# A change to a kernel

A Trainium2 kernel in raw Bass. Each change is traced through the code before it is run; then its result is given, and at the end why.

## The inputs

From the reference program:

~~~python
kernel_name = 'mk_prb_d1_jaxref_r4_e74d09'
~~~

The reference program's inputs, by name, type and shape:

~~~text
L0_attn_x: float32 [4, 2048, 256]
L0_attn_Wq: float32 [256, 256]
L0_attn_bq: float32 [256]
L0_attn_Wk: float32 [256, 256]
L0_attn_bk: float32 [256]
L0_attn_Wv: float32 [256, 256]
L0_attn_bv: float32 [256]
L0_attn_Wo: float32 [256, 256]
L0_attn_bo: float32 [256]
L0_ffn_k0: bool [512, 1024]
L0_ffn_k1: bool [1024, 1024]
L0_ffn_k2: bool [1024, 256]
L0_ffn_s0: float32 []
L0_ffn_s1: float32 []
L0_ffn_s2: float32 []
~~~

## The kernel

This version passes the check below. Parts that the changes do not touch are left out, as marked.

~~~python
from contextlib import ExitStack
import numpy as np
import concourse.bass as bass
from concourse import mybir
ALU = mybir.AluOpType
ACT = mybir.ActivationFunctionType
AX = mybir.AxisListType
F32 = mybir.dt.float32
F32R = mybir.dt.float32r
BF16 = mybir.dt.bfloat16
U8 = mybir.dt.uint8
I32 = mybir.dt.int32
P = 128
B, N, D, H = 4, 2048, 256, 16
DH = D // H
T = B * N
G = B * H
F = 1024
C = 512
NC = T // C
CB = N // C
TT = C // P
DT = D // P
FT = F // P
KT = N // P
PARTS = 3
AUG = 6 * DH
ROWS = AUG + PARTS
EPS = 1e-5
SCALE = 1.0 / float(np.sqrt(np.float32(D)))
SAFE = 40.0
THETA = 10000.0
HEADS = 4
PASSES = G // HEADS
STEPS = HEADS * KT
PBUF = 4
BANKS = 3
FFN_FROM = 2
PIECES = 4
ACT_TURN = 25
SPLIT_AT = 44
SUMS = 2 * FT
GROUPS = SUMS + TT
# ... lines 44 to 49 left out
    size = {n: max(m for k, m, _ in tasks if k == n) + 1 for n, _, _ in tasks}
# ... lines 51 to 62 left out
TURNS, ENDS, ORDER = zip(*(turns(p) for p in (False, True)))
def groups_before(i, projects):
    return (GROUPS + TT) * i - CB * TT if projects else GROUPS * i
def ahead(b, r, n):
    return (b, r + n) if r + n < CB else (b + 1, r + n - CB)
def exists(last_batch, r, n):
    return not last_batch or r + n < CB
def prepare(nc, a, w, scratch):
    ctx = ExitStack()
    with ctx:
        def sb(name, shape, dt):
            return ctx.enter_context(nc.sbuf_tensor(name, shape, dt))
        def sem(name):
            return ctx.enter_context(nc.semaphore(name))
# ... lines 77 to 90 left out
        wqk = sb("wqk", [P, 2, DT, D], F32)
        wv = sb("wv", [P, DT, D], F32)
        bqk = sb("bqk", [P, 2, DT], F32)
        bv = sb("bv", [P, D], F32)
        ident = sb("ident", [P, P], F32)
        per_head_f = sb("per_head_f", [P, 32], F32)
        per_head = sb("per_head", [P, 32], BF16)
        qk = sb("qk", [P, 4, C], F32)
        swapped = sb("swapped", [P, 2, C], F32)
        by_cos = sb("by_cos", [P, 2, C], F32)
# ... lines 101 to 105 left out
        v_sb = sb("v_sb", [P, 2, H, TT, DH], F32)
        k0 = sb("k0", [P, 2 * DT, F], U8)
        k1 = sb("k1", [P, FT, F], U8)
        k2 = sb("k2", [P, FT, D], U8)
        d0 = sb("d0", [P, DT, F], BF16)
        s_in = sb("s_in", [P, 3], F32)
        sign = sb("sign", [P, 3], F32)
        size = sb("size", [P, 3], F32)
        sign2 = sb("sign2", [P, 3], F32)
        sign_n = sb("sign_n", [P, 3], F32)
        scale01 = sb("scale01", [P, 1], F32)
# ... lines 117 to 125 left out
        ps_t = ctx.enter_context(nc.psum_tensor("ps_t", [P, DT, C], F32))
        ps_p = ctx.enter_context(nc.psum_tensor("ps_p", [P, 2, C], F32))
        ps_v = ctx.enter_context(nc.psum_tensor("ps_v", [P, TT, D], F32))
        ps_n = ctx.enter_context(nc.psum_tensor("ps_n", [P, 2, C], F32))
        chunk_loaded = [sem(f"chunk_loaded{u}") for u in range(2)]
        ident_loaded = sem("ident_loaded")
        weights_loaded = sem("weights_loaded")
        tables_loaded = sem("tables_loaded")
        ffn_loaded = sem("ffn_loaded")
# ... lines 135 to 142 left out
        signs_ready = sem("signs_ready")
        d0_ready = sem("d0_ready")
# ... lines 145 to 151 left out
        v_done = sem("v_done")
        norm_done = sem("norm_done")
        v_ready = sem("v_ready")
        v_stored = [sem(f"v_stored{u}") for u in range(2)]
        swap_begun = sem("swap_begun")
        swap_done = sem("swap_done")
        turn_step = sem("turn_step")
        turn_done = sem("turn_done")
        split_step = sem("split_step")
        parts_ready = sem("parts_ready")
# ... lines 162 to 178 left out
        def _(sp):
            sp.dma_start(ident[:], a["ident"]).then_inc(ident_loaded, 16)
            for n, name in enumerate(("Wq", "Wk")):
                sp.dma_start(wqk[:, n], a[name].rearrange("(k p) n -> p k n", p=P)).then_inc(weights_loaded, 16)
            for n, name in enumerate(("bq", "bk")):
                sp.dma_start(bqk[:, n], a[name].rearrange("(m p) -> p m", p=P), allow_slow_non_contiguous=True).then_inc(weights_loaded, 16)
            sp.dma_start(per_head_f[:], a["per_head"]).then_inc(weights_loaded, 16)
            sp.dma_start(wv[:], a["Wv"].rearrange("(k p) n -> p k n", p=P)).then_inc(weights_loaded, 16)
            sp.dma_start(bv[:], a["bv"].rearrange("(o n) -> o n", o=1).broadcast_to([P, D])).then_inc(weights_loaded, 16)
            sp.dma_start(cos[:], a["cos"]).then_inc(tables_loaded, 16)
            sp.dma_start(sin[:], a["sin"]).then_inc(tables_loaded, 16)
            for n, name in enumerate(("s0", "s1", "s2")):
                sp.dma_start(s_in[:, n:n + 1], a[name].broadcast_to([P, 1])).then_inc(ffn_loaded, 16)
            sp.dma_start(k0[:], a["k0"].rearrange("(k p) n -> p k n", p=P)).then_inc(ffn_loaded, 16)
            sp.dma_start(k1[:], a["k1"].rearrange("(k p) n -> p k n", p=P)).then_inc(ffn_loaded, 16)
            sp.dma_start(k2[:], a["k2"].rearrange("(k p) n -> p k n", p=P)).then_inc(ffn_loaded, 16)
            sp.wait_ge(consts_ready, 1)
            sp.dma_start(scratch["shift"][1:PARTS].rearrange("a g n -> (a g) n"), zero[:]).then_inc(fill_stored, 16)
            sp.sem_inc(xnT_stored[0], 16)
            sp.sem_inc(xnT_stored[1], 16)
            for u in range(2):
                sp.sem_inc(v_stored[u], 16)
                sp.sem_inc(parts_stored[u], 16)
            with sp.Fori(0, B) as b:
                for r in range(CB):
                    u = r % 2
                    sp.wait_ge(xnT_ready, 4 * b + (r + 1))
                    sp.dma_start(xnT_out[4 * b + r], xnT[:, u]).then_inc(xnT_stored[u], 16)
                    for j in range(4):
                        sp.wait_ge(parts_ready, 16 * b + (4 * r + j + 3))
                        sp.dma_start((q_out if j < DT else k_out)[b, j % DT, r], parts[:, j % 2]).then_inc(parts_stored[j % 2], 16)
                    sp.dma_start(v_out[b, r], v_sb[:, u].rearrange("p h t d -> p h (t d)")).then_inc(v_stored[u], 16)
            sp.wait_ge(fill_ready, 2)
            sp.dma_start(scratch["shift"][0], fill[:]).then_inc(fill_stored, 16)
            sp.wait_ge(fill_stored, 32)
            for u in range(2):
                sp.wait_ge(xnT_stored[u], 16 * (NC // 2 + 1))
                sp.wait_ge(v_stored[u], 16 * (NC // 2 + 1))
                sp.wait_ge(parts_stored[u], 16 * (2 * NC + 1))
        @block.scalar
        def _(act):
            for u in range(2):
                act.dma_start(x_chunk[:, u], x_c[0, u]).then_inc(chunk_loaded[u], 16)
            def deviation(n, u):
                act.wait_ge(var_ready, n + 1)
                nc.scalar.activation(std[:, u], var[:, u], ACT.Sqrt, bias=eps[:, 0:1], scale=1.0 / D).then_inc(std_ready, 1)
            def normalise(b, r):
                u = r % 2
                act.wait_ge(ln_ready, 4 * b + (r + 1))
                act.wait_ge(xn_used, 4 * b + (r + 1))
                for t in range(TT):
                    last = nc.scalar.activation(xn[:, u, t], x_chunk[:, u, t], ACT.Identity,
                                                bias=shift_ln[:, u, t:t + 1], scale=rstd[:, u, t:t + 1])
                last.then_inc(xn_ready, 1)
            def load_x(b, r, then):
                u = r % 2
                act.wait_ge(xn_ready, 4 * b + (r + 1))
                act.dma_start(x_chunk[:, u], x_c[then[0], then[1]]).then_inc(chunk_loaded[u], 16)
            def transposed(b, r):
                u = r % 2
                act.wait_ge(xn_used, 4 * b + (r + 3))
                act.wait_ge(xnT_stored[u], 32 * b + 16 * (r // 2 + 1))
                nc.scalar.activation(xnT[:, u].rearrange("p k n -> p (k n)"), ps_t[:].rearrange("p k n -> p (k n)"),
                                     ACT.Copy).then_inc(xnT_ready, 1)
            act.sem_inc(xn_used, 2)
            act.sem_inc(square_ready, 2)
            deviation(0, 0)
            normalise(0, 0)
            load_x(0, 0, (0, 2))
            deviation(1, 1)
            transposed(0, 0)
            def batch(b, last_batch):
                for r in range(CB):
                    act.wait_ge(weights_loaded, 16 * 7)
                    for j in range(4):
                        if j == 2 and exists(last_batch, r, 1):
                            normalise(*ahead(b, r, 1))
                            if exists(last_batch, r, 3):
                                load_x(*ahead(b, r, 1), ahead(b, r, 3))
                        bias = bqk[:, j // DT, j % DT:j % DT + 1]
                        act.wait_ge(proj_ready, 16 * b + (4 * r + j + 1))
                        act.wait_ge(turn_done, 16 * b + (4 * r + j + 1))
                        nc.scalar.activation(qk[:, j], ps_p[:, j % 2], ACT.Identity, bias=bias).then_inc(qk_ready, 1)
                        if j == 0:
                            act.wait_ge(norm_done, 4 * b + (r + 1))
                        nc.scalar.activation(square[:, j], ps_p[:, j % 2], ACT.Square, bias=bias).then_inc(square_ready, 1)
                    if exists(last_batch, r, 1):
                        transposed(*ahead(b, r, 1))
                    if exists(last_batch, r, 2):
                        deviation(4 * b + (r + 2), r % 2)
                    if last_batch:
                        part = slice(r * FT // CB, (r + 1) * FT // CB)
                        if r < DT:
                            nc.scalar.activation(w["w0"][:, r], d0[:, r], ACT.Copy, scale=sign[:, 0:1])
                        nc.scalar.activation(w["w1"][:, part].rearrange("p k n -> p (k n)"), k1[:, part].rearrange("p k n -> p (k n)"),
                                             ACT.Identity, bias=sign_n[:, 1:2], scale=sign2[:, 1:2])
                        nc.scalar.activation(w["w2"][:, part].rearrange("p k n -> p (k n)"), k2[:, part].rearrange("p k n -> p (k n)"),
                                             ACT.Identity, bias=minus_one[:, 0:1], scale=2.0)
            with act.Fori(0, B - 1) as b:
                batch(b, False)
            act.wait_ge(d0_ready, 1)
            act.wait_ge(signs_ready, 1)
            act.wait_ge(ffn_loaded, 16 * 6)
            batch(B - 1, True)
            act.wait_ge(bound2_ready, 1)
            nc.scalar.activation(bound[:], bound2[:], ACT.Sqrt).then_inc(bound_ready, 1)
        @block.tensor
        def _(pe):
            def turn(b, r):
                u = r % 2
                pe.wait_ge(xn_ready, 4 * b + (r + 1))
                for t in range(TT):
                    for k in range(DT):
                        last = nc.tensor.transpose(ps_t[:, k, t * P:(t + 1) * P], xn[:, u, t, k * P:(k + 1) * P], ident[:])
                last.then_inc(xn_used, 1)
            def batch(b, last_batch):
                for r in range(CB):
                    u = r % 2
                    pe.wait_ge(weights_loaded, 16 * 7)
                    pe.wait_ge(xnT_ready, 4 * b + (r + 1))
                    for j in range(4):
                        pe.wait_ge(square_ready, 16 * b + (4 * r + j + 1))
                        for k in range(DT):
                            last = nc.tensor.matmul(ps_p[:, j % 2], wqk[:, j // DT, k, (j % DT) * P:(j % DT + 1) * P], xnT[:, u, k],
                                                    start=(k == 0), stop=(k == DT - 1))
                        last.then_inc(proj_ready, 1)
                    if exists(last_batch, r, 1):
                        turn(*ahead(b, r, 1))
                    pe.wait_ge(v_ready, 4 * b + (r + 1))
                    for t in range(TT):
                        for k in range(DT):
                            last = nc.tensor.matmul(ps_v[:, t], xnT[:, u, k, t * P:(t + 1) * P], wv[:, k],
                                                    start=(k == 0), stop=(k == DT - 1))
                    last.then_inc(v_done, 1)
                    pe.wait_ge(consts_ready, 1)
                    pe.wait_ge(square_ready, 16 * b + (4 * r + 6))
                    pe.wait_ge(norm_used, 4 * b + (r + 1))
                    for j in range(4):
                        last = nc.tensor.matmul(ps_n[32 * j:32 * j + 32, u], per_head[:], square[:, j], start=True, stop=True)
                    last.then_inc(norm_done, 1)
            pe.wait_ge(ident_loaded, 16)
            pe.sem_inc(norm_done, 1)
            turn(0, 0)
            with pe.Fori(0, B - 1) as b:
                batch(b, False)
            batch(B - 1, True)
            pe.wait_ge(worst_ready, 1)
            nc.tensor.transpose(ps_t[0:1, 0, 0:P], worst[:], ident[:]).then_inc(worst_turned, 1)
            pe.wait_ge(bound_ready, 1)
            nc.tensor.matmul(ps_t[0:G, 1, 0:1], ones[:], bound[:], start=True, stop=True).then_inc(bound_spread, 1)
        @block.gpsimd
        def _(pool):
            pool.wait_ge(tables_loaded, 32)
            pool.sem_inc(turn_done, 4)
            with pool.Fori(0, B) as b:
                for r in range(CB):
                    for j in range(4):
                        at = slice(r * C, (r + 1) * C)
                        n = 4 * r + j
                        pool.wait_ge(qk_ready, 16 * b + (n + 1))
                        nc.gpsimd.tensor_tensor(by_cos[:, j % 2], qk[:, j], cos[:, at], ALU.mult).then_inc(turn_step, 1)
                        pool.wait_ge(swap_done, 16 * b + (n + 1))
                        nc.gpsimd.tensor_tensor(swapped[:, j % 2], swapped[:, j % 2], sin[:, at], ALU.mult).then_inc(turn_step, 1)
                        pool.wait_ge(turn_step, 32 * b + (2 * n + 2))
                        pool.wait_ge(parts_ready, 16 * b + (n + 1))
                        nc.gpsimd.tensor_tensor(turned[:, j % 2], by_cos[:, j % 2], swapped[:, j % 2], ALU.add).then_inc(turn_done, 1)
        @block.vector
        def _(dve):
            steps = [0]
            def done(ins, on=None):
                steps[0] += 1
                ins.then_inc(bound_step, 1)
                dve.wait_ge(bound_step, steps[0])
# ... lines 352 to 359 left out
            def sums(bb, rr):
                u, n = rr % 2, 4 * bb + rr
                dve.wait_ge(chunk_loaded[u], 32 * bb + 16 * (rr // 2 + 1))
                for t in range(TT):
                    last = nc.vector.bn_stats(stats[:, u, t], x_chunk[:, u, t])
                last.then_inc(stat_done, 1)
                even, odd = stats[:, u, :, 1], stats[:, u, :, 4]
                dve.wait_ge(stat_done, n + 1)
                nc.vector.tensor_tensor(mean2[:, u], even, odd, ALU.add)
                nc.vector.tensor_tensor(diff[:, u], even, odd, ALU.subtract)
                nc.vector.tensor_tensor(var[:, u], stats[:, u, :, 2], stats[:, u, :, 5], ALU.add).then_inc(stat_step, 1)
                dve.wait_ge(stat_step, 2 * n + 1)
                nc.vector.scalar_tensor_tensor(out=diff[:, u], in0=diff[:, u], scalar=D / 4.0, in1=diff[:, u],
                                               op0=ALU.mult, op1=ALU.mult).then_inc(stat_step, 1)
                dve.wait_ge(stat_step, 2 * n + 2)
                nc.vector.tensor_tensor(var[:, u], var[:, u], diff[:, u], ALU.add).then_inc(var_ready, 1)
            def factors(bb, rr):
                u, n = rr % 2, 4 * bb + rr
                dve.wait_ge(std_ready, n + 1)
                nc.vector.reciprocal(rstd[:, u], std[:, u]).then_inc(rstd_done, 1)
                dve.wait_ge(rstd_done, n + 1)
                nc.vector.scalar_tensor_tensor(out=shift_ln[:, u], in0=mean2[:, u], scalar=-0.5, in1=rstd[:, u],
                                               op0=ALU.mult, op1=ALU.mult).then_inc(ln_ready, 1)
            sums(0, 0)
            factors(0, 0)
            dve.wait_ge(weights_loaded, 16 * 7)
            nc.vector.tensor_copy(per_head[:], per_head_f[:]).then_inc(consts_ready, 1)
            dve.wait_ge(ffn_loaded, 16 * 6)
            nc.vector.tensor_tensor(d0[:], k0[:, 0:DT], k0[:, DT:2 * DT], ALU.subtract).then_inc(d0_ready, 1)
            done(nc.vector.tensor_scalar(sign2[:], s_in[:], 0.0, 2.0, ALU.is_ge, ALU.mult))
            done(nc.vector.tensor_scalar(sign[:], sign2[:], -1.0, None, ALU.add))
            done(nc.vector.tensor_tensor(size[:], s_in[:], sign[:], ALU.mult))
            done(nc.vector.tensor_scalar(sign2[:], sign[:], 2.0, None, ALU.mult))
            done(nc.vector.tensor_scalar(scale01[:], size[:, 0:1], size[:, 1:2], 8.0, ALU.mult, ALU.mult))
            done(nc.vector.tensor_tensor(w["scale"][:], scale01[:], s_in[:, 2:3], ALU.mult))
            nc.vector.tensor_scalar(sign_n[:], sign[:], -1.0, None, ALU.mult).then_inc(signs_ready, 1)
            def swap(b, n):
                dve.wait_ge(qk_ready, 16 * b + (n + 1))
                dve.wait_ge(turn_done, 16 * b + (n + 3))
                dve.sem_inc(swap_begun, 1)
                nc.vector.stream_shuffle(swapped[:, n % 2], qk[:, n % 4], [i ^ 1 for i in range(32)]).then_inc(swap_done, 1)
            def keep_norms(b, r):
                dve.wait_ge(norm_done, 4 * b + (r + 2))
                dve.wait_ge(norm_used, 4 * b + (r + 2))
                nc.vector.tensor_tensor(norms[:], norms[:], ps_n[:, r % 2], ALU.max).then_inc(norm_used, 1)
            def split(b, n):
                x, p = turned[:, n % 2], parts[:, n % 2]
                dve.wait_ge(turn_done, 16 * b + (n + 5))
                dve.wait_ge(parts_stored[n % 2], 128 * b + 16 * (n // 2 + 1))
                nc.vector.tensor_copy(p[:, 0], x).then_inc(split_step, 1)
                dve.wait_ge(split_step, 48 * b + (3 * n + 1))
                nc.vector.tensor_tensor(rest[:, n % 2], x, p[:, 0], ALU.subtract).then_inc(split_step, 1)
                dve.wait_ge(split_step, 48 * b + (3 * n + 2))
                nc.vector.tensor_copy(p[:, 1], rest[:, n % 2]).then_inc(split_step, 1)
                dve.wait_ge(split_step, 48 * b + (3 * n + 3))
                nc.vector.tensor_tensor(p[:, 2], rest[:, n % 2], p[:, 1], ALU.subtract).then_inc(parts_ready, 1)
            def bound_scores():
                dve.wait_ge(worst_turned, 1)
                done(nc.vector.tensor_copy(worst_row[:], ps_t[0:1, 0, 0:P]))
                done(nc.vector.tensor_tensor(prod[:], worst_row[:, 0:P // 2], worst_row[:, P // 2:P], ALU.mult))
                nc.vector.tensor_reduce(bound2[:], prod[:], AX.X, ALU.max).then_inc(bound2_ready, 1)
                dve.wait_ge(bound2_ready, 1)
                nc.vector.tensor_scalar(w["loose"][:], bound2[:], (SAFE / SCALE) ** 2, 0.0, ALU.is_le, ALU.is_equal).then_inc(fill_ready, 1)
            def spread_bound():
                dve.wait_ge(bound_spread, 1)
                done(nc.vector.tensor_scalar(bcol[:], ps_t[0:G, 1, 0:1], -1.0, None, ALU.mult))
                nc.vector.tensor_scalar(fill[:], zero[0:G], bcol[:, 0:1], None, ALU.add).then_inc(fill_ready, 1)
            def batch(b, last_batch):
                for r in range(CB):
                    u, n = r % 2, 4 * r
                    another = exists(last_batch, r, 1)
                    swap(b, n + 2)
                    split(b, n)
                    swap(b, n + 3)
                    split(b, n + 1)
                    if exists(last_batch, r, 2):
                        sums(*ahead(b, r, 2))
                    if not another:
                        keep_norms(b, r)
                        dve.wait_ge(norm_used, NC + 2)
                        nc.vector.tensor_reduce(worst[:], norms[:], AX.X, ALU.max).then_inc(worst_ready, 1)
                        split(b, n + 2)
                        bound_scores()
                    else:
                        split(b, n + 2)
                    if exists(last_batch, r, 2):
                        factors(*ahead(b, r, 2))
                    dve.wait_ge(v_done, 4 * b + (r + 1))
                    dve.wait_ge(v_stored[u], 32 * b + 16 * (r // 2 + 1))
                    for t in range(TT):
                        last = nc.vector.tensor_tensor(v_sb[:, u, :, t], ps_v[:, t].rearrange("p (h d) -> p h d", d=DH),
                                                       bv[:].rearrange("p (h d) -> p h d", d=DH), ALU.add)
                    last.then_inc(v_ready, 1)
                    if another:
                        keep_norms(b, r)
                        swap(b, n + 4)
                    split(b, n + 3)
                    if another:
                        swap(b, n + 5)
                    else:
                        spread_bound()
            sums(0, 1)
            factors(0, 1)
            swap(0, 0)
            swap(0, 1)
            with dve.Fori(0, B - 1) as b:
                batch(b, False)
            batch(B - 1, True)
def maxima(nc, w, scratch):
    ctx = ExitStack()
    with ctx:
        def sb(name, shape, dt):
            return ctx.enter_context(nc.sbuf_tensor(name, shape, dt))
        def sem(name):
            return ctx.enter_context(nc.semaphore(name))
# ... lines 475 to 479 left out
        ps = ctx.enter_context(nc.psum_tensor("ps_max", [P, 2, N], F32))
# ... lines 481 to 489 left out
        def _(sp):
            loose = sp.value_load(w["loose"][0:1, 0:1], min_val=0, max_val=1)
            with sp.If(loose > 0):
                with sp.Fori(0, G) as g:
                    sp.wait_ge(scores_ready, KT * g + KT)
                    load_rows(nc, sp, scratch, g, q_rows, k_rows, rows_loaded)
                    sp.wait_ge(shift_ready, g + 1)
                    for n in range(PARTS):
                        sp.dma_start(shift_out[g, n], parts[:, n], allow_slow_non_contiguous=True).then_inc(shift_stored, 16)
                sp.wait_ge(shift_stored, 16 * PARTS * (G + 1))
        @block.tensor
        def _(pe):
            loose = pe.value_load(w["loose"][0:1, 0:1], min_val=0, max_val=1)
            with pe.If(loose > 0):
                pe.sem_inc(scores_ready, KT)
                with pe.Fori(0, G) as g:
                    pe.wait_ge(rows_loaded, 16 * LOADS * g + 16 * LOADS)
                    for t in range(KT):
                        pe.wait_ge(scores_used, KT * g + (t + 1))
                        for c in range(CB):
                            last = nc.tensor.matmul(ps[:, t % 2, c * C:(c + 1) * C], q_rows[:, t * P:(t + 1) * P],
                                                    k_rows[:, c * C:(c + 1) * C], start=True, stop=True)
                        last.then_inc(scores_ready, 1)
                pe.wait_ge(scores_used, KT * G + 2)
        @block.vector
        def _(dve):
            loose = dve.value_load(w["loose"][0:1, 0:1], min_val=0, max_val=1)
            with dve.If(loose > 0):
                dve.sem_inc(scores_used, 2)
                dve.sem_inc(shift_stored, 16 * PARTS)
                with dve.Fori(0, G) as g:
                    for t in range(KT):
                        dve.wait_ge(scores_ready, KT * g + (KT + t + 1))
                        nc.vector.tensor_reduce(least[:, t:t + 1], ps[:, t % 2], AX.X, ALU.max, negate=True).then_inc(scores_used, 1)
                    dve.wait_ge(scores_used, KT * g + (KT + 2))
                    dve.wait_ge(shift_stored, 16 * PARTS * g + 16 * PARTS)
                    nc.vector.tensor_copy(parts[:, 0], least[:]).then_inc(split_step, 1)
                    dve.wait_ge(split_step, 3 * g + 1)
                    nc.vector.tensor_tensor(rest[:], least[:], parts[:, 0], ALU.subtract).then_inc(split_step, 1)
                    dve.wait_ge(split_step, 3 * g + 2)
                    nc.vector.tensor_copy(parts[:, 1], rest[:]).then_inc(split_step, 1)
                    dve.wait_ge(split_step, 3 * g + 3)
                    nc.vector.tensor_tensor(parts[:, 2], rest[:], parts[:, 1], ALU.subtract).then_inc(shift_ready, 1)
K_LOADS = (0, 3), (0, 2), (0, 1)
Q_LOADS = (0, 3), (1, 2), (2, 1)
LOADS = len(K_LOADS) + len(Q_LOADS)
def load_rows(nc, sp, scratch, g, q_rows, k_rows, loaded):
    k_head, q_head = (scratch[name].rearrange("a (g d) n -> g a d n", d=DH) for name in ("k", "q"))
    row = 0
    for (k_from, count), (part, _) in zip(K_LOADS, Q_LOADS):
        to = slice(row, row + count * DH)
        sp.dma_start(k_rows[to, :], k_head[g, k_from:k_from + count]).then_inc(loaded, 16)
        sp.dma_start(q_rows[to, :], q_head[g, part:part + 1].broadcast_to([count, DH, N])).then_inc(loaded, 16)
        row += count * DH
def attend(nc, a, w, scratch, out):
    ctx = ExitStack()
    with ctx:
        def sb(name, shape, dt):
            return ctx.enter_context(nc.sbuf_tensor(name, shape, dt))
        def sem(name):
            return ctx.enter_context(nc.semaphore(name))
# ... lines 551 to 564 left out
        rest = sb("rest_sum", [P, TT, D], F32)
        bo = sb("bo", [P, D], F32)
        wo = sb("wo", [P, DT, D], F32)
        headsT = sb("headsT", [P, DT, C], F32)
        y = sb("y", [P, TT, D], F32)
        last_headsT = probs[:, :, 0:DT * C].rearrange("p r (k n) -> p r k n", k=DT)
        last_y = probs[:, :, DT * C:DT * C + TT * D].rearrange("p r (t d) -> p r t d", t=TT)
        ps_s = ctx.enter_context(nc.psum_tensor("ps_s", [P, 2, 2, C], F32))
        ps_o = ctx.enter_context(nc.psum_tensor("ps_o", [P, C], F32))
        ps_f = ctx.enter_context(nc.psum_tensor("ps_f", [P, BANKS, C], F32))
        rows_loaded = [sem(f"rows_loaded{u}") for u in range(2)]
        v_loaded = [sem(f"v_loaded{u}") for u in range(2)]
        consts_loaded = sem("out_consts_loaded")
        xT_loaded = sem("xT_loaded")
        x_loaded = sem("x_loaded")
        y_loaded = sem("y_loaded")
        last_loaded = [sem(f"last_loaded{r}") for r in range(CB)]
        rows_set = sem("rows_set")
        turn_begun = sem("turn_begun")
        place_begun = sem("place_begun")
        v_placed = sem("v_placed")
# ... lines 586 to 614 left out
        def _(sp):
            def load_head(g, u):
                load_rows(nc, sp, scratch, g, q_rows[:, u], k_rows[:, u], rows_loaded[u])
                sp.dma_start(q_rows[AUG:ROWS, u], shift_in[g]).then_inc(rows_loaded[u], 16)
            def load_v(g, u):
                sp.dma_start(v_in[:, u], v_src[g]).then_inc(v_loaded[u], 16)
            def store_head(i, j):
                u = j % 2
                sp.wait_ge(heads_ready, HEADS * i + (j + 1))
                for c in range(CB):
                    sp.dma_start(out_rows[HEADS * i + j, :, c * C:(c + 1) * C], heads[32 * c:32 * c + DH, u]).then_inc(heads_stored[u], 16)
            def one_pass(b, r, last):
                i = CB * b + r
                projects = not (type(b) is int and b == 0)
                sp.wait_ge(rest_stored, 16 * i + 16)
                sp.sem_inc(turn_begun, 1)
                sp.dma_start(rest[:], x_src[b, r]).then_inc(x_loaded, 16)
                if projects:
                    for u in range(2):
                        sp.wait_ge(heads_stored[u], 2 * 16 * CB * CB * b + 16 * CB)
                        sp.sem_inc(turn_begun, 1)
                    sp.wait_ge(y_stored, 16 * i - 16 * (CB - 1))
                    sp.sem_inc(turn_begun, 1)
                    sp.dma_start(headsT[:], heads_src[b - 1, r]).then_inc(y_loaded, 16)
                    sp.dma_start(y[:], rest_out[b - 1, r]).then_inc(y_loaded, 16)
                for j in range(HEADS):
                    u = j % 2
                    if not last or j < 2:
                        sp.wait_ge(scores_ready, 2 * STEPS * i + 2 * KT * (j + 1))
                        load_head(HEADS * i + (j + 2), u)
                        sp.wait_ge(v_placed, HEADS * i + (j + 1))
                        sp.sem_inc(turn_begun, 1)
                        load_v(HEADS * i + (j + 2), u)
                    if j == 1 and not last:
                        sp.wait_ge(xT_split, i + 1)
                        sp.sem_inc(turn_begun, 1)
                        sp.dma_start(xT[:], xT_src[b, r + 1] if r < CB - 1 else xT_src[b + 1, 0]).then_inc(xT_loaded, 16)
                    if j == 2 and projects:
                        sp.wait_ge(group_used, groups_before(i, True) + (ORDER[True][GROUPS + TT - 1] + 1 + BANKS))
                        sp.sem_inc(turn_begun, 1)
                        sp.dma_start(y_out[b - 1, r], y[:]).then_inc(y_stored, 16)
                    if j >= 1:
                        store_head(i, j - 1)
                sp.wait_ge(group_used, groups_before(i, projects) + (len(ORDER[projects]) + BANKS))
                sp.sem_inc(turn_begun, 1)
                sp.dma_start(rest_out[b, r], rest[:]).then_inc(rest_stored, 16)
                store_head(i, HEADS - 1)
# ... lines 662 to 664 left out
            load_head(1, 1)
            load_v(1, 1)
            sp.dma_start(bo[:], a["bo"].rearrange("(o n) -> o n", o=1).broadcast_to([P, D])).then_inc(consts_loaded, 16)
            sp.dma_start(wo[:], a["Wo"].rearrange("(k p) n -> p k n", p=P)).then_inc(consts_loaded, 16)
            sp.sem_inc(rest_stored, 16)
            sp.sem_inc(y_stored, 16)
            sp.sem_inc(heads_stored[0], 16 * CB)
# ... lines 672 to 689 left out
        @block.scalar
        def _(act):
            def exponentials(i, s):
                for half in range(2):
                    act.wait_ge(scores_ready, 2 * STEPS * i + (2 * s + half + 1))
                    if half == 0:
                        act.wait_ge(pv_done, STEPS * i + (s + 1))
                    nc.scalar.activation(probs[:, s % PBUF, half * 2 * C:(half + 1) * 2 * C],
                                         ps_s[:, half].rearrange("p c n -> p (c n)"), ACT.Exp, scale=SCALE).then_inc(probs_ready, 1)
            for s in range(ACT_TURN):
                exponentials(0, s)
            with act.Fori(0, PASSES - 1) as i:
                for s in range(ACT_TURN, STEPS + ACT_TURN):
                    exponentials(i, s)
            for s in range(ACT_TURN, STEPS):
                exponentials(PASSES - 1, s)
        @block.tensor
        def _(pe):
            def scores(i, s):
                j, t = s // KT, s % KT
                u = j % 2
                if t == 0:
                    pe.wait_ge(rows_loaded[u], 16 * (LOADS + 1) * 2 * i + 16 * (LOADS + 1) * (j // 2 + 1))
                for half in range(2):
                    pe.wait_ge(probs_ready, 2 * STEPS * i + (2 * s + half + 1))
                    for c in range(2 * half, 2 * half + 2):
                        last = nc.tensor.matmul(ps_s[:, half, c % 2], k_rows[0:ROWS, u, t * P:(t + 1) * P],
                                                q_rows[0:ROWS, u, c * C:(c + 1) * C], start=True, stop=True)
                    last.then_inc(scores_ready, 1)
            def weigh(i, s):
                j, t = s // KT, s % KT
                u = j % 2
                if t == 0:
                    pe.wait_ge(v_placed, HEADS * i + (j + 1))
                    pe.wait_ge(raw_ready, HEADS * i + (j + 2))
                pe.wait_ge(probs_ready, 2 * STEPS * i + (2 * s + 4))
                for c in range(CB):
                    last = nc.tensor.matmul(ps_o[32 * c:32 * c + 2 * DH], v_ones[:, u, t], probs[:, s % PBUF, c * C:(c + 1) * C],
                                            start=(t == 0), stop=(t == KT - 1))
                last.then_inc(pv_done, 1)
# ... lines 730 to 758 left out
            def one_pass(i, projects, last=False):
                for s in range(FFN_FROM, STEPS + FFN_FROM, 2):
                    if s < STEPS or not last:
                        scores(i, s)
                    for n, m in TURNS[projects][s] + TURNS[projects][s + 1]:
                        beside(i, projects, n, m)
                    if s < STEPS or not last:
                        scores(i, s + 1)
                    weigh(i, s - 2)
                    weigh(i, s - 1)
            pe.sem_inc(pv_done, PBUF)
            pe.wait_ge(rows_set, 1)
            pe.wait_ge(consts_loaded, 32)
            scores(0, 0)
            scores(0, 1)
            with pe.Fori(0, CB) as i:
                one_pass(i, False)
            with pe.Fori(CB, PASSES - 1) as i:
                one_pass(i, True)
            one_pass(PASSES - 1, True, last=True)
            pe.wait_ge(group_used, groups_before(PASSES, True) + BANKS)
            pe.wait_ge(raw_ready, G + 2)
            for r in range(CB):
# ... lines 782 to 790 left out
        def _(pool):
            nc.gpsimd.memset(k_rows[AUG:ROWS, :, :], 1.0).then_inc(rows_set, 1)
            pool.wait_ge(rows_set, 1)
            nc.gpsimd.memset(v_ones[:], 1.0).then_inc(rows_set, 1)
            pool.wait_ge(rows_set, 2)
            pool.sem_inc(probs_ready, 2)
            pool.wait_ge(consts_loaded, 32)
            def place(i, j):
                u = j % 2
                pool.wait_ge(v_loaded[u], 32 * i + 16 * (j // 2 + 1))
                pool.wait_ge(raw_ready, HEADS * i + (j + 1))
                pool.sem_inc(place_begun, 1)
                nc.gpsimd.tensor_copy(v_ones[:, u, :, 0:DH], v_in[:, u]).then_inc(v_placed, 1)
            def one_pass(i, last=False):
                for j in range(HEADS):
                    u = j % 2
                    if j < HEADS - 1 or not last:
                        place(i, j + 1)
                    if j == 0:
                        pool.wait_ge(x_loaded, 16 * i + 16)
                        for t in range(TT):
                            add = nc.gpsimd.tensor_tensor(rest[:, t], rest[:, t], bo[:], ALU.add)
                        add.then_inc(rest_ready, 1)
                    pool.wait_ge(sums_inverted, PIECES * HEADS * i + PIECES * (j + 1))
                    nc.gpsimd.tensor_tensor(heads[:, u], heads[:, u], sums[:, u], ALU.mult).then_inc(heads_ready, 1)
            place(0, 0)
            with pool.Fori(0, PASSES - 1) as i:
                one_pass(i)
            one_pass(PASSES - 1, last=True)
        @block.vector
        def _(dve):
            def finish(i, j):
                u = j % 2
                dve.wait_ge(heads_stored[u], 32 * CB * i + 16 * CB * (j // 2 + 1))
                dve.wait_ge(pv_done, STEPS * i + (KT * (j + 1) + PBUF))
                nc.vector.tensor_copy(heads[:, u], ps_o[:]).then_inc(raw_ready, 1)
                dve.wait_ge(raw_ready, HEADS * i + (j + 3))
                dve.sem_inc(tail_begun, 1)
                nc.vector.stream_shuffle(sums[:, u], heads[:, u], [DH] * 32).then_inc(sums_spread, 1)
            def invert(i, j, piece):
                at = sums[:, j % 2, piece * (C // PIECES):(piece + 1) * (C // PIECES)]
                dve.wait_ge(sums_spread, HEADS * i + (j + 1))
                nc.vector.reciprocal(at, at).then_inc(sums_inverted, 1)
            def take(i, projects, n):
# ... lines 835 to 844 left out
                elif n < GROUPS:
# ... lines 846 to 848 left out
                    nc.vector.scalar_tensor_tensor(out=rest[:, t], in0=ps_f[:, bank, 0:D], scalar=w["scale"][:, 0:1], in1=rest[:, t],
                                                   op0=ALU.mult, op1=ALU.add).then_inc(group_used, 1)
                else:
                    t = n - GROUPS
                    if t == 0:
                        dve.wait_ge(y_loaded, 32 * i - 32 * (CB - 1))
                    nc.vector.tensor_tensor(y[:, t], ps_f[:, bank, 0:D], y[:, t], ALU.add).then_inc(group_used, 1)
            def split(i):
                dve.wait_ge(xT_loaded, 16 * i + 16)
                nc.vector.tensor_copy(xT_hi[:], xT[:]).then_inc(xT_high, 1)
                dve.wait_ge(xT_high, i + 1)
                nc.vector.tensor_tensor(xT_lo[:], xT[:], xT_hi[:].bitcast(F32), ALU.subtract).then_inc(xT_split, 1)
            def one_pass(i, projects, last=False):
                for s in range(FFN_FROM, STEPS + FFN_FROM, 2):
                    for n in ENDS[projects][s] + ENDS[projects][s + 1]:
                        take(i, projects, n)
                    if s % KT == 0:
                        finish(i, s // KT - 1)
                    if s > KT and s % KT // 2 in range(1, PIECES + 1):
                        invert(i, s // KT - 1, s % KT // 2 - 1)
                    if s == SPLIT_AT and not last:
                        split(i + 1)
                for piece in range(PIECES):
                    invert(i, HEADS - 1, piece)
            dve.sem_inc(raw_ready, 2)
            dve.sem_inc(group_used, BANKS)
            split(0)
            with dve.Fori(0, CB) as i:
                one_pass(i, False)
            with dve.Fori(CB, PASSES - 1) as i:
                one_pass(i, True)
            one_pass(PASSES - 1, True, last=True)
            for r in range(CB):
                for t in range(TT):
                    bank = (ps_f[:, t] if t < BANKS else ps_o)[:, 0:D]
                    dve.wait_ge(last_done, TT * r + t + 1)
                    nc.vector.tensor_tensor(last_y[:, r, t], bank, last_y[:, r, t], ALU.add).then_inc(last_ready, 1)
def layer(nc, a, out):
    def dram(name, shape, dt):
        return nc.dram_tensor(name, shape, dt, kind="Internal").ap()
# ... lines 889 to 897 left out
    with ExitStack() as ctx:
        w = {
            "w0": ctx.enter_context(nc.sbuf_tensor("ffn_w0", [P, DT, F], F32R)),
            "w1": ctx.enter_context(nc.sbuf_tensor("ffn_w1", [P, FT, F], F32R)),
            "w2": ctx.enter_context(nc.sbuf_tensor("ffn_w2", [P, FT, D], F32R)),
            "scale": ctx.enter_context(nc.sbuf_tensor("ffn_scale", [P, 1], F32)),
            "loose": ctx.enter_context(nc.sbuf_tensor("loose", [1, 1], I32)),
# ... lines 905 to 908 left out
def tables():
    inv = np.float32(1.0) / np.float32(THETA) ** (np.arange(0, DH, 2, dtype=np.float32) / np.float32(DH))
    angle = np.arange(N, dtype=np.float32)[None, :] * np.repeat(inv.astype(np.float32), 2)[:, None]
    sign = np.where(np.arange(DH) % 2 == 0, np.float32(-1), np.float32(1))[:, None]
    cos = np.tile(np.cos(angle), (P // DH, 1)).astype(np.float32)
    sin = np.tile(np.sin(angle) * sign, (P // DH, 1)).astype(np.float32)
    same = (np.arange(P)[:, None] // DH == np.arange(32)[None, :] // (32 * DH // P)).astype(np.float32)
    return {"cos": cos, "sin": sin, "ident": np.eye(P, dtype=np.float32), "per_head": same}
INPUTS = {"x": "L0_attn_x", "Wq": "L0_attn_Wq", "bq": "L0_attn_bq", "Wk": "L0_attn_Wk", "bk": "L0_attn_bk", "Wv": "L0_attn_Wv",
          "bv": "L0_attn_bv", "Wo": "L0_attn_Wo", "bo": "L0_attn_bo", "k0": "L0_ffn_k0", "k1": "L0_ffn_k1", "k2": "L0_ffn_k2",
          "s0": "L0_ffn_s0", "s1": "L0_ffn_s1", "s2": "L0_ffn_s2"}
def kernel(**inputs):
# ... lines 921 to 931 left out
    for name, x in arrays.items():
        args[name[3:]] = nc.dram_tensor(name, x.shape, mybir.dt.from_np(x.dtype), kind="ExternalInput").ap()
    out = nc.dram_tensor("out_y", (B, N, D), F32, kind="ExternalOutput").ap()
# ... lines 935 to 938 left out
~~~

## The check

Each version is built for the chip and then run in the instruction-level simulator with its race detector on. The run must end, and the outputs must be finite and agree with the reference within bounds. A version can fail by a data race, a semaphore race, a deadlock, NaN or inf, wrong values, a read of memory that it has not written, or a refusal by the build. The simulator fills memory that was never written with NaN and refuses most reads of bytes that still belong to an earlier tile.

## Change 1, to the kernel above

~~~diff
--- before.py
+++ after.py
@@ -27,6 +27,7 @@
 AUG = 6 * DH
 ROWS = AUG + PARTS
 EPS = 1e-5
+ADDED = 1
 SCALE = 1.0 / float(np.sqrt(np.float32(D)))
 SAFE = 40.0
 THETA = 10000.0
@@ -91,7 +92,6 @@
         wqk = sb("wqk", [P, 2, DT, D], F32)
         wv = sb("wv", [P, DT, D], F32)
         bqk = sb("bqk", [P, 2, DT], F32)
-        bv = sb("bv", [P, D], F32)
         ident = sb("ident", [P, P], F32)
         per_head_f = sb("per_head_f", [P, 32], F32)
         per_head = sb("per_head", [P, 32], BF16)
@@ -152,6 +152,7 @@
         v_done = sem("v_done")
         norm_done = sem("norm_done")
         v_ready = sem("v_ready")
+        store_begun = sem("store_begun")
         v_stored = [sem(f"v_stored{u}") for u in range(2)]
         swap_begun = sem("swap_begun")
         swap_done = sem("swap_done")
@@ -184,7 +185,6 @@
                 sp.dma_start(bqk[:, n], a[name].rearrange("(m p) -> p m", p=P), allow_slow_non_contiguous=True).then_inc(weights_loaded, 16)
             sp.dma_start(per_head_f[:], a["per_head"]).then_inc(weights_loaded, 16)
             sp.dma_start(wv[:], a["Wv"].rearrange("(k p) n -> p k n", p=P)).then_inc(weights_loaded, 16)
-            sp.dma_start(bv[:], a["bv"].rearrange("(o n) -> o n", o=1).broadcast_to([P, D])).then_inc(weights_loaded, 16)
             sp.dma_start(cos[:], a["cos"]).then_inc(tables_loaded, 16)
             sp.dma_start(sin[:], a["sin"]).then_inc(tables_loaded, 16)
             for n, name in enumerate(("s0", "s1", "s2")):
@@ -207,6 +207,8 @@
                     for j in range(4):
                         sp.wait_ge(parts_ready, 16 * b + (4 * r + j + 3))
                         sp.dma_start((q_out if j < DT else k_out)[b, j % DT, r], parts[:, j % 2]).then_inc(parts_stored[j % 2], 16)
+                    sp.wait_ge(v_ready, 4 * b + (r + 2))
+                    sp.sem_inc(store_begun, 1)
                     sp.dma_start(v_out[b, r], v_sb[:, u].rearrange("p h t d -> p h (t d)")).then_inc(v_stored[u], 16)
             sp.wait_ge(fill_ready, 2)
             sp.dma_start(scratch["shift"][0], fill[:]).then_inc(fill_stored, 16)
@@ -245,11 +247,11 @@
             deviation(0, 0)
             normalise(0, 0)
             load_x(0, 0, (0, 2))
+            transposed(0, 0)
             deviation(1, 1)
-            transposed(0, 0)
             def batch(b, last_batch):
                 for r in range(CB):
-                    act.wait_ge(weights_loaded, 16 * 7)
+                    act.wait_ge(weights_loaded, 16 * 6)
                     for j in range(4):
                         if j == 2 and exists(last_batch, r, 1):
                             normalise(*ahead(b, r, 1))
@@ -264,6 +266,10 @@
                         nc.scalar.activation(square[:, j], ps_p[:, j % 2], ACT.Square, bias=bias).then_inc(square_ready, 1)
                     if exists(last_batch, r, 1):
                         transposed(*ahead(b, r, 1))
+                    act.wait_ge(v_done, 4 * b + (r + 1))
+                    act.wait_ge(v_stored[r % 2], 32 * b + 16 * (r // 2 + 1))
+                    nc.scalar.activation(v_sb[:, r % 2].rearrange("p h t d -> p t h d"), ps_v[:].rearrange("p t (h d) -> p t h d", d=DH),
+                                         ACT.Copy).then_inc(v_ready, 1)
                     if exists(last_batch, r, 2):
                         deviation(4 * b + (r + 2), r % 2)
                     if last_batch:
@@ -294,7 +300,7 @@
             def batch(b, last_batch):
                 for r in range(CB):
                     u = r % 2
-                    pe.wait_ge(weights_loaded, 16 * 7)
+                    pe.wait_ge(weights_loaded, 16 * 6)
                     pe.wait_ge(xnT_ready, 4 * b + (r + 1))
                     for j in range(4):
                         pe.wait_ge(square_ready, 16 * b + (4 * r + j + 1))
@@ -336,11 +342,17 @@
                         at = slice(r * C, (r + 1) * C)
                         n = 4 * r + j
                         pool.wait_ge(qk_ready, 16 * b + (n + 1))
+                        if j == ADDED + 1:
+                            pool.wait_ge(turn_done, 16 * b + (n + 3))
                         nc.gpsimd.tensor_tensor(by_cos[:, j % 2], qk[:, j], cos[:, at], ALU.mult).then_inc(turn_step, 1)
                         pool.wait_ge(swap_done, 16 * b + (n + 1))
                         nc.gpsimd.tensor_tensor(swapped[:, j % 2], swapped[:, j % 2], sin[:, at], ALU.mult).then_inc(turn_step, 1)
+                        if j == ADDED:
+                            continue
                         pool.wait_ge(turn_step, 32 * b + (2 * n + 2))
                         pool.wait_ge(parts_ready, 16 * b + (n + 1))
+                        if j == ADDED + 1:
+                            pool.wait_ge(turn_done, 16 * b + (n + 4))
                         nc.gpsimd.tensor_tensor(turned[:, j % 2], by_cos[:, j % 2], swapped[:, j % 2], ALU.add).then_inc(turn_done, 1)
         @block.vector
         def _(dve):
@@ -382,17 +394,8 @@
                                                op0=ALU.mult, op1=ALU.mult).then_inc(ln_ready, 1)
             sums(0, 0)
             factors(0, 0)
-            dve.wait_ge(weights_loaded, 16 * 7)
+            dve.wait_ge(weights_loaded, 16 * 6)
             nc.vector.tensor_copy(per_head[:], per_head_f[:]).then_inc(consts_ready, 1)
-            dve.wait_ge(ffn_loaded, 16 * 6)
-            nc.vector.tensor_tensor(d0[:], k0[:, 0:DT], k0[:, DT:2 * DT], ALU.subtract).then_inc(d0_ready, 1)
-            done(nc.vector.tensor_scalar(sign2[:], s_in[:], 0.0, 2.0, ALU.is_ge, ALU.mult))
-            done(nc.vector.tensor_scalar(sign[:], sign2[:], -1.0, None, ALU.add))
-            done(nc.vector.tensor_tensor(size[:], s_in[:], sign[:], ALU.mult))
-            done(nc.vector.tensor_scalar(sign2[:], sign[:], 2.0, None, ALU.mult))
-            done(nc.vector.tensor_scalar(scale01[:], size[:, 0:1], size[:, 1:2], 8.0, ALU.mult, ALU.mult))
-            done(nc.vector.tensor_tensor(w["scale"][:], scale01[:], s_in[:, 2:3], ALU.mult))
-            nc.vector.tensor_scalar(sign_n[:], sign[:], -1.0, None, ALU.mult).then_inc(signs_ready, 1)
             def swap(b, n):
                 dve.wait_ge(qk_ready, 16 * b + (n + 1))
                 dve.wait_ge(turn_done, 16 * b + (n + 3))
@@ -404,6 +407,11 @@
                 nc.vector.tensor_tensor(norms[:], norms[:], ps_n[:, r % 2], ALU.max).then_inc(norm_used, 1)
             def split(b, n):
                 x, p = turned[:, n % 2], parts[:, n % 2]
+                if n % 4 == ADDED:
+                    dve.wait_ge(turn_done, 16 * b + (n + 4))
+                    dve.wait_ge(turn_step, 32 * b + (2 * n + 2))
+                    dve.wait_ge(parts_ready, 16 * b + (n + 1))
+                    nc.vector.tensor_tensor(x, by_cos[:, n % 2], swapped[:, n % 2], ALU.add).then_inc(turn_done, 1)
                 dve.wait_ge(turn_done, 16 * b + (n + 5))
                 dve.wait_ge(parts_stored[n % 2], 128 * b + 16 * (n // 2 + 1))
                 nc.vector.tensor_copy(p[:, 0], x).then_inc(split_step, 1)
@@ -444,12 +452,6 @@
                         split(b, n + 2)
                     if exists(last_batch, r, 2):
                         factors(*ahead(b, r, 2))
-                    dve.wait_ge(v_done, 4 * b + (r + 1))
-                    dve.wait_ge(v_stored[u], 32 * b + 16 * (r // 2 + 1))
-                    for t in range(TT):
-                        last = nc.vector.tensor_tensor(v_sb[:, u, :, t], ps_v[:, t].rearrange("p (h d) -> p h d", d=DH),
-                                                       bv[:].rearrange("p (h d) -> p h d", d=DH), ALU.add)
-                    last.then_inc(v_ready, 1)
                     if another:
                         keep_norms(b, r)
                         swap(b, n + 4)
@@ -462,6 +464,15 @@
             factors(0, 1)
             swap(0, 0)
             swap(0, 1)
+            dve.wait_ge(ffn_loaded, 16 * 6)
+            nc.vector.tensor_tensor(d0[:], k0[:, 0:DT], k0[:, DT:2 * DT], ALU.subtract).then_inc(d0_ready, 1)
+            done(nc.vector.tensor_scalar(sign2[:], s_in[:], 0.0, 2.0, ALU.is_ge, ALU.mult))
+            done(nc.vector.tensor_scalar(sign[:], sign2[:], -1.0, None, ALU.add))
+            done(nc.vector.tensor_tensor(size[:], s_in[:], sign[:], ALU.mult))
+            done(nc.vector.tensor_scalar(sign2[:], sign[:], 2.0, None, ALU.mult))
+            done(nc.vector.tensor_scalar(scale01[:], size[:, 0:1], size[:, 1:2], 8.0, ALU.mult, ALU.mult))
+            done(nc.vector.tensor_tensor(w["scale"][:], scale01[:], s_in[:, 2:3], ALU.mult))
+            nc.vector.tensor_scalar(sign_n[:], sign[:], -1.0, None, ALU.mult).then_inc(signs_ready, 1)
             with dve.Fori(0, B - 1) as b:
                 batch(b, False)
             batch(B - 1, True)
@@ -565,6 +576,8 @@
         rest = sb("rest_sum", [P, TT, D], F32)
         bo = sb("bo", [P, D], F32)
         wo = sb("wo", [P, DT, D], F32)
+        bv = sb("bv", [P, DT], F32)
+        bv_wide = sb("bv_wide", [P, DT, P], F32)
         headsT = sb("headsT", [P, DT, C], F32)
         y = sb("y", [P, TT, D], F32)
         last_headsT = probs[:, :, 0:DT * C].rearrange("p r (k n) -> p r k n", k=DT)
@@ -579,6 +592,9 @@
         x_loaded = sem("x_loaded")
         y_loaded = sem("y_loaded")
         last_loaded = [sem(f"last_loaded{r}") for r in range(CB)]
+        bv_spread = sem("bv_spread")
+        bias_made = sem("bias_made")
+        bias_ready = sem("bias_ready")
         rows_set = sem("rows_set")
         turn_begun = sem("turn_begun")
         place_begun = sem("place_begun")
@@ -665,6 +681,7 @@
             load_head(1, 1)
             load_v(1, 1)
             sp.dma_start(bo[:], a["bo"].rearrange("(o n) -> o n", o=1).broadcast_to([P, D])).then_inc(consts_loaded, 16)
+            sp.dma_start(bv[:], a["bv"].rearrange("(k p) -> p k", p=P), allow_slow_non_contiguous=True).then_inc(consts_loaded, 16)
             sp.dma_start(wo[:], a["Wo"].rearrange("(k p) n -> p k n", p=P)).then_inc(consts_loaded, 16)
             sp.sem_inc(rest_stored, 16)
             sp.sem_inc(y_stored, 16)
@@ -768,9 +785,13 @@
                     weigh(i, s - 1)
             pe.sem_inc(pv_done, PBUF)
             pe.wait_ge(rows_set, 1)
-            pe.wait_ge(consts_loaded, 32)
+            pe.wait_ge(consts_loaded, 48)
             scores(0, 0)
             scores(0, 1)
+            pe.wait_ge(bv_spread, 1)
+            for k in range(DT):
+                last = nc.tensor.matmul(ps_f[:, 0, 0:D], bv_wide[:, k], wo[:, k], start=(k == 0), stop=(k == DT - 1))
+            last.then_inc(bias_made, 1)
             with pe.Fori(0, CB) as i:
                 one_pass(i, False)
             with pe.Fori(CB, PASSES - 1) as i:
@@ -794,7 +815,7 @@
             nc.gpsimd.memset(v_ones[:], 1.0).then_inc(rows_set, 1)
             pool.wait_ge(rows_set, 2)
             pool.sem_inc(probs_ready, 2)
-            pool.wait_ge(consts_loaded, 32)
+            pool.wait_ge(bias_ready, 1)
             def place(i, j):
                 u = j % 2
                 pool.wait_ge(v_loaded[u], 32 * i + 16 * (j // 2 + 1))
@@ -871,8 +892,15 @@
                 for piece in range(PIECES):
                     invert(i, HEADS - 1, piece)
             dve.sem_inc(raw_ready, 2)
+            dve.wait_ge(consts_loaded, 48)
+            for k in range(DT):
+                last = nc.vector.tensor_copy(bv_wide[:, k], bv[:, k:k + 1].broadcast_to([P, P]))
+            last.then_inc(bv_spread, 1)
+            split(0)
+            dve.wait_ge(bias_made, 1)
+            nc.vector.tensor_tensor(bo[:], bo[:], ps_f[:, 0, 0:D], ALU.add).then_inc(bias_ready, 1)
+            dve.wait_ge(bias_ready, 1)
             dve.sem_inc(group_used, BANKS)
-            split(0)
             with dve.Fori(0, CB) as i:
                 one_pass(i, False)
             with dve.Fori(CB, PASSES - 1) as i:
~~~

### Trace

1. The hunks, in order.
 - `ADDED = 1` is a new constant.
 - `bv` [P, D] leaves `prepare`, with its DMA, so the waits on `weights_loaded` fall from 16 * 7 to 16 * 6 on ACT, PE and DVE.
 - `store_begun` is new. The sync queue waits on `v_ready` before the V store.
 - ACT swaps the order of `transposed(0, 0)` and `deviation(1, 1)`. It takes over the copy of `ps_v` to `v_sb` and its increment of `v_ready`.
 - Pool skips the add for j == 1 and gains two waits on `turn_done` at j == 2.
 - DVE `split` does that add for n % 4 == 1 and increments `turn_done`.
 - The `d0`/sign block moves after `swap(0, 1)`, and the V add leaves DVE `batch`.
 - `attend` gains `bv` [P, DT], `bv_wide`, three semaphores, a DMA, a matmul pair into `ps_f[:, 0, 0:D]` and an update of `bo`.

2. `weights_loaded`: the DMAs left are two for `wqk`, two for `bqk`, one for `per_head_f` and one for `wv`. Six times 16 is 96, which matches 16 * 6 in all three places.

3. `v_ready` levels. The PE line `pe.wait_ge(v_ready, 4 * b + (r + 1))` passes its first trip (value 1) before any V copy, so one initial increment exists; its line is among 352 to 359, not printed. ACT's copy at (b, r) then brings the value to 4b + r + 2, the level in the new `sp.wait_ge(v_ready, 4 * b + (r + 2))`. For r = 0, 1, 3 of b = 0 the levels are 2, 3, 5. The V store is ordered behind its writer.

4. ACT's V copy operands. `ps_v` [P, 4, 256] F32 is 4 KiB per partition, two banks, read as p t h d: a partition dim and three free dims. The output is `v_sb`, F32 in SBUF. The Trainium skill's PSUM page lets ScalarE read PSUM. PE's write is closed by `act.wait_ge(v_done, 4 * b + (r + 1))` and the next PE write by `v_ready`. The half of `v_sb` is free after `v_stored[r % 2]` reaches 32b + 16(r // 2 + 1): for r = 0 the initial 16, for r = 2 one store more.

5. Swapped start on ACT: `transposed(0, 0)` needs `xn_used` at 3 (2 from ACT, 1 from `turn(0, 0)`) and `xnT_stored[0]` at 16 from the sync queue. `turn(0, 0)` needs `xn_ready` 1, issued by `normalise(0, 0)` earlier. `deviation(1, 1)` then waits for `sums(0, 1)`, which waits for nothing of `transposed`, but sits after `factors(0, 0)` on DVE. Both progress.

6. Levels of `turn_done`. Pool adds 4 at the start. Turn m, counted from 0 within b = 0, takes the value from m + 4 to m + 5. So turn 0 gives 5, turn 1 gives 6, turn 2 gives 7, and turn 3 gives 8. Before the change Pool made every one of these increments. After it, turn 1 comes only from DVE, inside `split(b, n)` with n % 4 == 1.

7. Is the order of increments between the two engines fixed? DVE waits for 4 + n = 5 before its add, so turn 0 is in. Pool at n = 2 waits `turn_done` for n + 4 = 6 before its add, so turn 1 is in. The increments are chained, and the same chain covers `by_cos[:, 1]`, which Pool rewrites at n = 3 after that wait. No ambiguity arises here.

8. Can DVE get to `split(0, 1)`? The DVE order, which no hunk alters, is `swap(0, 0)`, `swap(0, 1)`, the moved block, then in `batch`: `swap(b, n + 2)`, `split(b, n)`, `swap(b, n + 3)`, `split(b, n + 1)`. Take b = 0, r = 0, n = 0:
 - `swap(0, 0)`: `turn_done` >= 3, met by the initial 4.
 - `swap(0, 1)`: >= 4, met.
 - `swap(0, 2)`: >= 5, met once Pool finishes turn 0, which needs `swap_done` 1 and `parts_ready` 1.
 - `split(0, 0)`: 0 % 4 is not 1, so no add; it waits for >= 5, met.
 - `swap(0, 3)`: `dve.wait_ge(turn_done, 16 * b + (n + 3))` with n = 3 asks for 6.
 - `split(0, 1)`: holds the add that raises 5 to 6.

 The wait for 6 stands ahead of the instruction that makes 6, on one in-order queue.

9. Can another engine supply the 6? Pool at n = 1 does the two products and then runs `continue`, with no increment of `turn_done`. At n = 2 it passes `turn_done` >= 5 and does its `by_cos` product, waits for `swap_done` 3 (given by `swap(0, 2)`), does its second product, then meets `if j == ADDED + 1:` and `pool.wait_ge(turn_done, 16 * b + (n + 4))`, which is 6. Its own increment comes after that wait. ACT, PE and the sync queue have no line that increments `turn_done`; the unprinted declarations and setup lines carry no needed term, since the initial value of 4 is printed at Pool. DVE's unprinted 352 to 359 come before the loop. Could they add to `turn_done`? The passing code's count of 4 is already exact: `split(0, 0)` waits for 5 as proof that turn 0 is finished. One more there would let it read `turned` before the add, so such an increment is excluded.

10. The result of step 9 is a closed cycle: DVE is at `swap(0, 3)` wanting 6, and Pool at turn 2 wanting 6, with the only producer behind DVE's own wait. ACT stops soon after: `act.wait_ge(turn_done, ...)` at r = 1, j = 1 asks for 6. The sync queue stops at `parts_ready`. No timing avoids this, because neither wait depends on speed.

11. Anything reported before that point? The moved block runs before the loop and `ffn_loaded` comes from six sync DMAs, three scalars and three weights, issued without a wait; `act.wait_ge(signs_ready, 1)` is later than the stop. `done` steps are sequential on DVE. No unordered access turned up in the first trip.

12. `attend`, briefly. `consts_loaded` takes three DMAs, 48. `bv_wide` is written by DVE before `bv_spread`, the matmul follows, and `bo` is updated after `bias_made`; Pool waits for `bias_ready`. The DMA of `bv` has the shape style of `bqk` with `allow_slow_non_contiguous=True`. Growth is about 1 KiB per partition plus 8 bytes; the total cannot be formed from printed lines. `take` and `beside` are partly left out. In the run these matter only after `prepare` ends.

13. Weighing: the only fault met is the wait in `swap(0, 3)` for the add that sits in the later `split(0, 1)`. It is certain on every schedule and comes in the first trip. The forecast is that the run would stop for ever in `prepare`, with DVE and Pool both waiting for `turn_done` to reach 6.

Verdict before the run: it deadlocks (chance of passing: 3 in 100).

### Result

The version deadlocked.

~~~text
DeadlockException: Deadlock detected!
simulate(): machine quiescent with 15 timeline(s) still parked — deadlock:
  Core 0: DVE waits for PL, PL waits for DVE.
  The program has branches, so an instruction said to be still to come may never run.
  Core 0: DVE is stuck at I-1304 (EventSemaphore, just before kernel.py:403): turn_done (Sem133) is 5 and must be >= 6. PL I-1033 (TensorTensor, kernel.py:356) adds 1 on each pass of its loop, and PL is stuck in that loop at I-1056; 19 more instructions would add to it.
  Core 0: PL is stuck at I-1056 (TensorTensor, kernel.py:356): turn_done (Sem133) is 5 and must be >= 6. DVE I-1315 (TensorTensor, kernel.py:414) would add 1, but comes 4 instructions after I-1304, where DVE is stuck; 19 more instructions would add to it.
  Core 0: SP is stuck at I-9635 (FusedRegOps, just before kernel.py:209): parts_ready (Sem135) is 3 and must be >= 4. DVE I-1297 (TensorTensor, kernel.py:423) adds 1 on each pass of its loop, and DVE is stuck in that loop at I-1304; 31 more instructions would add to it.
  Core 0: ACT is stuck at I-340 (Activation, kernel.py:226): var_ready (Sem109) is 2 and mus
~~~

## Trying a fix

Steps 8 to 10 found it: I-1304 is the wait in `swap(0, 3)`, I-1056 Pool's at turn 2, both at 5 of 6. The add I-1315 must stay on DVE but precede `swap(b, n + 3)`; its inputs need only earlier swaps and splits.

~~~diff
--- before.py
+++ after.py
@@ -406,11 +406,11 @@
                 dve.wait_ge(norm_used, 4 * b + (r + 2))
                 nc.vector.tensor_tensor(norms[:], norms[:], ps_n[:, r % 2], ALU.max).then_inc(norm_used, 1)
+            def add_turned(b, n):
+                dve.wait_ge(turn_done, 16 * b + (n + 4))
+                dve.wait_ge(turn_step, 32 * b + (2 * n + 2))
+                dve.wait_ge(parts_ready, 16 * b + (n + 1))
+                nc.vector.tensor_tensor(turned[:, n % 2], by_cos[:, n % 2], swapped[:, n % 2], ALU.add).then_inc(turn_done, 1)
             def split(b, n):
                 x, p = turned[:, n % 2], parts[:, n % 2]
-                if n % 4 == ADDED:
-                    dve.wait_ge(turn_done, 16 * b + (n + 4))
-                    dve.wait_ge(turn_step, 32 * b + (2 * n + 2))
-                    dve.wait_ge(parts_ready, 16 * b + (n + 1))
-                    nc.vector.tensor_tensor(x, by_cos[:, n % 2], swapped[:, n % 2], ALU.add).then_inc(turn_done, 1)
                 dve.wait_ge(turn_done, 16 * b + (n + 5))
                 dve.wait_ge(parts_stored[n % 2], 128 * b + 16 * (n // 2 + 1))
@@ -439,4 +439,5 @@
                     swap(b, n + 2)
                     split(b, n)
+                    add_turned(b, n + ADDED)
                     swap(b, n + 3)
                     split(b, n + 1)
~~~

DVE now raises `turn_done` to 6 before `swap(0, 3)` asks for it. The add needs `turn_step` 4, from Pool's two products after `swap(0, 1)`, and `parts_ready` 2, both available by then. The chain of increments and the reuse of `turned`, `by_cos` and `swapped` stay guarded. The remaining risk is a fault that the stop hid: the V copy on ACT, or the bias product in `attend`. The printed levels there agree, so a pass is likely. Chance of passing: 85 in 100.

The patched version passed the check.

The run confirms that the reordering ends the deadlock in the simulator; the patched version was not run on a chip. The patch cures the fault, and the add stays on DVE. "only earlier swaps and splits" is false: it also reads Pool's products, made from ACT's `qk`. `turn_step` 4 counts turn 0's two products as well. The initial `parts_ready` of 2 rested on left-out lines. No hunk was tested alone.

## Why change 1 failed

The rule comes from the code's order and the message: an instruction behind a blocked wait on its own in-order queue cannot satisfy it. Before the change Pool made every turn, so no DVE wait on `turn_done` stood ahead of its own producer. The Trainium skill's TensorE page calls DVE strict FIFO, and its hang page lists unsatisfiable semaphore waits as a hang cause, so a chip would hang too (not run).

The trace in hindsight. The forecast before the first run was right. Step 8 decided it, and step 9 closed Pool's side.

A side remark in step 10 is false: "ACT stops soon after: `act.wait_ge(turn_done, ...)` at r = 1, j = 1 asks for 6". ACT stops earlier, in r = 0: `deviation(4 * b + (r + 2), r % 2)` waits for `var_ready` 3, made by `sums(0, 2)`, which stands behind `split(0, 1)` on DVE. The message shows `var_ready` at 2. Step 8's "which no hunk alters" is false of the list it gives: a hunk put the moved block there. The order of the swaps and splits, on which the step rests, is unaltered.

Step 3's initial `v_ready` increment and step 9's doubt rested on left-out lines. The message's 5 settles the latter, and the patched version's PE could not start V without the former. The `attend` changes of step 12 passed in the patched version.

To carry over. When an increment moves from one engine to another, list the receiving engine's waits that stand ahead of the moved increment in queue order, and check that none of them can be met only with that increment, directly or through another engine.
